# A change to a kernel

A Trainium2 kernel in raw Bass. Each change is traced through the code before it is run; then its result is given, and at the end why.

## The inputs

From the reference program:

~~~python
kernel_name = 'mk_seq_postln_d1_jaxref_r4_c38f5d'
~~~

The reference program's inputs, by name, type and shape:

~~~text
L0_attn_q: float32 [8, 1024, 256]
L0_attn_in_proj_weight: float32 [768, 256]
L0_attn_in_proj_bias: float32 [768]
L0_attn_out_w: float32 [256, 256]
L0_attn_out_b: float32 [256]
L0_attn_rel_pe: float32 [129, 16]
L0_ffn_w1: float32 [1024, 256]
L0_ffn_b1: float32 [1024]
L0_ffn_w2: float32 [256, 1024]
L0_ffn_b2: float32 [256]
~~~

## The kernel

This version passes the check below. Parts that the changes do not touch are left out, as marked.

~~~python
from contextlib import ExitStack
import concourse.bass as bass
from concourse import mybir
F32 = mybir.dt.float32
F32R = mybir.dt.float32r
ALU = mybir.AluOpType
ACT = mybir.ActivationFunctionType
AX_X = mybir.AxisListType.X
P = 128
TERM_Q = (0, 0, 1)
TERM_K = (1, 0, 0)
TERMS = len(TERM_Q)
PARTS = 2
def flat(ap, offset, dims):
    return bass.AP(tensor=ap.tensor, offset=ap.offset + offset, ap=[list(d) for d in dims])
def over(ap, count, at):
    dims = [list(d) for d in ap.ap]
    return bass.AP(tensor=ap.tensor, offset=ap.offset, ap=dims[:at] + [[0, count]] + dims[at:])
def post_ln_block(nc, x, w_in, b_in, w_out, b_out, rel, w1, b1, w2, b2, out):
    B, T, E = x.shape
    R, D = rel.shape
    H = E // D
    HID = w1.shape[0]
    REACH = R // 2
    NT = T // P
    HG = 2
    NG = H // HG
    G = B * NG
    KE = E // P
    KH = HID // P
    VC = D + 1
    PAD = 32
    HALF = REACH
    ROWS = TERMS * D
    QROWS = ROWS + 2
    ROW_TILE = P // HG
    SLOTS = 4
    RIGHT = NT - 2
    KCOLS = (RIGHT + NT + 1) * P
    EPS = 1e-5
    assert R == P + 1 and QROWS <= ROW_TILE and KE == 2 and T == 1024
    outer = ExitStack()
    with outer:
        def sem_in(ctx, name):
            return ctx.enter_context(nc.semaphore(name))
        def sb_in(ctx, name, shape, dt):
            return ctx.enter_context(nc.sbuf_tensor(name, shape, dt))
        q_scr = nc.dram_tensor("q_scr", [PARTS, G, HG * D, T], F32).ap()
        k_scr = nc.dram_tensor("k_scr", [PARTS, G, HG * D, KCOLS], F32).ap()
        v_scr = nc.dram_tensor("v_scr", [G, P, NT * HG * VC], F32).ap()
        BAND_ROW = 3 * P
        band_scr = nc.dram_tensor("band_scr", [SLOTS * HG * NT * P + 1, BAND_ROW], F32).ap()
        o_scr = nc.dram_tensor("o_scr", [B, H, 2, PAD, T // 2], F32).ap()
        inverse_scr = nc.dram_tensor("inverse_scr", [B * T // 512, H, 512], F32).ap()
# ... lines 55 to 65 left out
        TOK = 512
        TT = TOK // P
        HM = P // D
        SPREAD = P // H
        EARLY = 2
# ... lines 71 to 86 left out
        def load_queries(eng, i, c):
            for h in range(HG):
                r0 = h * ROW_TILE
                part = [q_scr[p, i * SLOTS + c, h * D:(h + 1) * D] for p in range(PARTS)]
                eng.dma_start(queries[r0:r0 + 2 * D, c % SLOTS].bitcast(F32),
                              over(part[0], 2, 0)).then_inc(s_q[c % SLOTS], 16)
                eng.dma_start(queries[r0 + 2 * D:r0 + 3 * D, c % SLOTS].bitcast(F32),
                              part[1]).then_inc(s_q[c % SLOTS], 16)
        def load_heads(sp, it, raw):
            a, b = it % EARLY, it // EARLY
            weights = o_scr[b, :, a, D, :]
            sp.dma_start(sums[:, a], weights.rearrange("h (c t) -> h c t", c=SPREAD)).then_inc(s_sums[a], 16)
            for m in range(KE):
                sp.dma_start(raw[:, a, m], o_scr[b, m * HM:(m + 1) * HM, a, 0:D, :]).then_inc(s_heads[a], 16)
        def load_residual(sp, it, raw):
            sp.dma_start(raw[:, it % EARLY], x_rows[it * TOK:(it + 1) * TOK, :]
                         .rearrange("(j p) e -> p j e", p=P)).then_inc(s_xin[it % EARLY], 16)
        def spread_inverse(sp, it, wide):
            a = it % EARLY
            sp.wait_ge(s_rec, it + 1)
            sp.dma_start(inverse_scr[it].rearrange("h (c t) -> h c t", c=SPREAD), inverse[:, a]).then_inc(s_invw[a], 16)
            sp.wait_ge(s_invw[a], 16 * (it // EARLY + 1))
            for m in range(KE):
                sp.dma_start(wide[:, a, m], over(inverse_scr[it, m * HM:(m + 1) * HM, :], D, 1)).then_inc(s_inv[a], 16)
        def invert(dve, it):
            a = it % EARLY
            dve.wait_ge(s_sums[a], 16 * (it // EARLY + 1))
            if it >= EARLY:
                dve.wait_ge(s_invw[a], 16 * (it // EARLY))
            nc.vector.reciprocal(inverse[:, a], sums[:, a]).then_inc(s_rec, 1)
        with ExitStack() as ctx:
            def sb(name, shape, dt):
                return sb_in(ctx, name, shape, dt)
            def sem(name):
                return sem_in(ctx, name)
# ... lines 122 to 129 left out
            bank = [ctx.enter_context(nc.psum_tensor(f"bank{i}", [P, 512], F32)) for i in range(8)]
# ... lines 131 to 169 left out
            PRODUCTS = 12
            token = sb("token", [P, 2], F32)
            STORES = 2 * PARTS + PARTS + 1
            s_passed = sem("waits_passed1")
            s_turned = sem("x_turned")
            s_job = sem("product_ready")
# ... lines 176 to 180 left out
            def key_pieces(half):
                if half == 0:
                    return [(0, HALF, RIGHT * P, bk_right), (HALF, 512, RIGHT * P, bk_left), (2 * P, 512, -2 * P, bk_right)]
                return [(0, 512, RIGHT * P + 512, bk_left), (0, 512, 512 - 2 * P, bk_right)]
# ... lines 185 to 199 left out
            FIRST_SIGN, LAST_JOB = 5, len(jobs) - 1
            block = ctx.enter_context(nc.Block())
            @block.sync
            def _(sp):
# ... lines 204 to 224 left out
                with sp.Fori(0, B // 2) as i:
                    for a in range(2):
                        b = i * 2 + a
                        def rows_of(scr, c):
                            return scr[c, bass.ds(b * NG, NG)].rearrange("g r t -> (g r) t").rearrange(
                                "(m p) t -> p m t", p=P)
                        sp.wait_ge(s_lo, b * 8 + 12)
                        sp.sem_inc(s_passed, 1)
                        for c in range(PARTS):
                            sp.dma_start(rows_of(k_scr, c)[:, :, 0:KCOLS - P],
# ... lines 235 to 238 left out
                        sp.wait_ge(s_vev, b * 4 + 8)
                        sp.sem_inc(s_passed, 1)
                        sp.dma_start(v_scr[bass.ds(b * NG, NG)].rearrange("g p c -> p g c"),
                                     v_s[:, a].rearrange("p g n h d -> p g (n h d)")).then_inc(s_store[a], 16)
                        sp.wait_ge(s_lo, b * 8 + 16)
                        sp.sem_inc(s_passed, 1)
                        for c in range(PARTS):
                            sp.dma_start(rows_of(q_scr, c), q_parts[:, a, c].bitcast(F32)).then_inc(s_store[a], 16)
# ... lines 247 to 253 left out
                def evacuate(n):
                    src, dst = jobs[n]
                    act.wait_ge(s_tr, n + 1)
                    nc.scalar.activation(dst, bank[n % 8][:, 0:len(src) * P], ACT.Copy).then_inc(s_eva, 1)
# ... lines 258 to 331 left out
                def evacuate(n):
                    src, dst = jobs[n]
                    dve.wait_ge(s_tr, n + 1)
                    nc.vector.tensor_copy(dst, bank[n % 8][:, 0:len(src) * P]).then_inc(s_evd, 1)
# ... lines 336 to 363 left out
                        def low_part(dst, src, hi, bias):
                            return nc.vector.scalar_tensor_tensor(out=dst, in0=src, scalar=bias, in1=hi.bitcast(F32),
                                                                  op0=ALU.add, op1=ALU.subtract)
# ... lines 367 to 380 left out
                                    bank[j][:, n * E:(n + 1) * E].rearrange("p (g h d) -> p g h d", g=NG, h=HG),
                                    bv_row[:].rearrange("p (g h d) -> p g h d", g=NG, h=HG), ALU.add)
                            last.then_inc(s_vev, 1)
                        for m in range(2):
                            for half in range(2):
                                n = m * 2 + half
                                col = slice(half * 512, (half + 1) * 512)
                                dve.wait_ge(s_hi, b * 8 + (n + 5))
                                low_part(q_parts[:, a, 1, m, col], bank[4 + n][:, :], q_parts[:, a, 0, m, col],
                                         bq_col[:, m:m + 1]).then_inc(s_lo, 1)
                evacuate(FIRST_SIGN)
                dve.wait_ge(s_sgn, 2)
                for j in range(2):
                    nc.vector.tensor_tensor_reduce(out=w2_s[:, j, :], in0=w2_s[:, j, :], in1=sgn2[:, j, :],
                                                   scale=1.0 / HID, scalar=0.0, op0=ALU.mult, op1=ALU.add,
                                                   accum_out=alpha2[:, j:j + 1]).then_inc(s_dve, 1)
                dve.wait_ge(s_dve, 5)
                for j in range(2):
                    nc.vector.tensor_copy(alpha2_wide[:, j, :], over(alpha2[:, j], P, 1)).then_inc(s_src, 1)
                for n in range(FIRST_SIGN + 2, len(jobs), 2):
                    evacuate(n)
                for j in range(KH):
                    nc.vector.tensor_tensor_reduce(out=w1_s[:, j, :], in0=w1_s[:, j, :], in1=sgn1[:, j, :],
                                                   scale=1.0 / E, scalar=0.0, op0=ALU.mult, op1=ALU.add,
                                                   accum_out=alpha1[:, j:j + 1])
            @block.tensor
            def _(pe):
                def turn_weights(n):
                    src, dst = jobs[n]
                    for j, a in enumerate(src):
                        last = nc.tensor.transpose(bank[n % 8][:, j * P:(j + 1) * P], a, ident[:])
                    last.then_inc(s_tr, 1)
                pe.wait_ge(s_set, 2)
                pe.wait_ge(s_two, 16)
                pe.wait_ge(s_repeat, 1)
                nc.tensor.matmul(bank[4][:, 0:2], repeat[:], rel_two[:],
                                 start=True, stop=True).then_inc(s_spread, 1)
                pe.wait_ge(s_win, 16)
                for n in range(4):
                    turn_weights(n)
                pe.wait_ge(s_dve, 1)
                pe.wait_ge(s_wout, 16)
                turn_weights(4)
                pe.wait_ge(s_eva, 3)
                pe.wait_ge(s_evd, 2)
                with pe.Fori(0, B // 2) as i:
                    for a in range(2):
                        b = i * 2 + a
                        job = 0
                        def free_bank():
                            if job < 4:
                                pe.wait_ge(s_vev, b * 4 + (job + 1))
                            elif job < 8:
                                pe.wait_ge(s_lo, b * 8 + (job + 1))
                            elif job < 12:
                                pe.wait_ge(s_xev, b * 4 + (job - 7))
                            else:
                                pe.wait_ge(s_lo, b * 8 + (job - 3))
                            return bank[job % 8]
                        pe.wait_ge(s_x[a], i * 16 + 16)
                        for half in range(2):
                            for kt in range(KE):
                                dst = free_bank()
                                for j in range(4):
                                    last = nc.tensor.transpose(dst[:, j * P:(j + 1) * P],
                                                               x_s[:, a, half * 4 + j, kt * P:(kt + 1) * P], ident[:])
                                last.then_inc(s_turned, 1)
                                job += 1
                        pe.wait_ge(s_xev, b * 4 + 4)
                        for what in (1, 2, 0):
                            if what == 2:
                                for n0 in range(0, NT, 2):
                                    dst = free_bank()
                                    for n in (n0, n0 + 1):
                                        for kt in range(KE):
                                            last = nc.tensor.matmul(dst[:, (n - n0) * E:(n - n0 + 1) * E],
                                                                    xT[:, a, kt, n * P:(n + 1) * P],
                                                                    wT[:, kt, 2 * E:3 * E],
                                                                    start=(kt == 0), stop=(kt == KE - 1))
                                    last.then_inc(s_job, 1)
                                    job += 1
                                continue
                            shift = HALF if what == 0 else 0
                            for m in range(2):
                                for half in range(2):
                                    dst = free_bank()
                                    for kt in range(KE):
                                        c0 = shift + half * 512
                                        last = nc.tensor.matmul(dst[:, :],
                                                                wT[:, kt, what * E + m * P:what * E + (m + 1) * P],
                                                                xT[:, a, kt, c0:c0 + 512],
                                                                start=(kt == 0), stop=(kt == KE - 1))
                                    last.then_inc(s_job, 1)
                                    job += 1
                pe.wait_ge(s_w, 16 * 2)
                pe.wait_ge(s_lo, 8 * B + 8)
                for n in range(FIRST_SIGN, len(jobs)):
                    if n == FIRST_SIGN:
                        pe.wait_ge(s_sgn, 1)
                    if n == FIRST_SIGN + 4:
                        pe.wait_ge(s_sgn, 2)
                    if n == LAST_JOB:
                        pe.wait_ge(s_src, 2)
                    if n >= 12:
                        pe.wait_ge(s_evd if n % 2 else s_eva, (n - 8) // 2 + 1)
                    turn_weights(n)
        with ExitStack() as ctx:
            def sb(name, shape, dt):
                return sb_in(ctx, name, shape, dt)
            def sem(name):
                return sem_in(ctx, name)
            QT = 4
            UNITS = 2 * NT
            CH = NT
            NM = NT // 2
            LOOK_AHEAD = 24
            BAND_STEPS = 3
            BANDS_OUT = 4
            NARROW = P + 2
            BY_ACT = 10
            PROBS = 8
            LOWEST = -3.0e38
            RING = 3
            LOOPS = (G - 4) // SLOTS
            FIRST, LAST = 1, 1 + LOOPS * SLOTS
            VCOLS = NT * HG * VC
            LOADS = 2 * HG
            READS = (2, 1, 1, 3)
            assert NT == 2 * QT and LAST <= G - 3
            keys = sb("keys", [P, SLOTS, KCOLS], F32R)
            values = sb("values", [P, SLOTS, VCOLS + P // 4], F32)
            band_all = sb("band_all", [P, 2 * P + SLOTS * NT * HG * 2 * P], F32)
            no_band = band_all[:, 0:2 * P]
            band = band_all[:, 2 * P:].rearrange("p (a m h e c) -> p a m h e c", a=SLOTS, m=NM, h=HG, e=2)
            band_out = carried[:].rearrange("p (a h e c) -> p a h e c", a=BANDS_OUT, h=HG, e=2)
            early_raw = band[:, 0, 0:NM // 2].rearrange("p m h e c -> p (m h e c)").rearrange(
                "p (a m t) -> p a m t", a=EARLY, m=KE)
            early_wide = band[:, 0, NM // 2:NM].rearrange("p m h e c -> p (m h e c)").rearrange(
                "p (a m t) -> p a m t", a=EARLY, m=KE)
            early_x = band[:, 1, 0:NM // 2].rearrange("p m h e c -> p (m h e c)").rearrange(
                "p (a t e) -> p a t e", a=EARLY, t=TT)
            probs = sb("probs", [P, PROBS, HG, 512], F32)
            partial_max = sb("partial_max", [P, 2, HG, QT, 2], F32)
            row_max = sb("row_max", [P, HG, 2, QT], F32)
            negative = sb("negative", [P, HG, 2, QT], F32)
            negative_parts = sb("negative_parts", [P, HG, PARTS, 2, QT], F32)
            zero = sb("zero", [P, HG, 2, QT], F32)
            minus_max = sb("minus_max", [HG * PARTS * NT, P], F32R)
            weighted_s = sb("weighted_s", [P, 2, 512], F32)
            ones = sb("ones", [2, 512], F32)
            token = sb("token2", [P, 2], F32)
            weigh_ps = [ctx.enter_context(nc.psum_tensor(f"weigh_ps{a}", [P, HG, 512], F32)) for a in range(2)]
            ring_ps = ctx.enter_context(nc.psum_tensor("ring_ps", [P, RING, 512], F32))
            sum_ps = ctx.enter_context(nc.psum_tensor("sum_ps", [P, 512], F32))
            s_set = sem("constants_set")
            s_one = sem("ones_in")
            s_k = [sem(f"keys_in{a}") for a in range(SLOTS)]
            s_v = [sem(f"values_in{a}") for a in range(SLOTS)]
            s_bp = sem("band_product_ready")
            s_be = sem("band_product_read")
            s_bf = sem("band_ends_filled")
            s_bw = [sem(f"band_written{a}") for a in range(BANDS_OUT)]
            s_b = [sem(f"band_in{m}") for m in range(NM)]
            s_look = sem("look_ready")
            s_seen = sem("look_read")
            s_rm = sem("row_max_ready")
            s_neg = sem("minus_max_ready")
            s_passed = sem("waits_passed")
            s_mm = sem("minus_max_split")
            s_turn = sem("minus_max_turned")
            s_tc = sem("minus_max_copied")
            s_min = [sem(f"minus_max_in{a}") for a in range(SLOTS)]
            s_sc = sem("scores_ready")
            s_pr = sem("probs_ready")
            s_av = sem("weighted_block_ready")
            s_ws = sem("weighted_sum_copied")
            s_ho = [sem(f"weighted_sum_stored{a}") for a in range(2)]
            def looks_at(step, u):
                return 0 <= step * UNITS + u + LOOK_AHEAD < G * UNITS
            TURN_AT = 10
            def turns_at(step, u):
                return u == TURN_AT and 0 <= step + 1 < G
            def bands_at(step, m):
                return 0 <= band_index(step, m) < G * NT
            def look_index(step, u):
                return step * UNITS + u + LOOK_AHEAD
            def band_index(step, m):
                return (step + BAND_STEPS) * NT + m - QT
            def turn_index(step, u):
                return step + 1
            def weighed(m):
                return (2 * m + 1, 2 * m) if m > QT else (2 * m, 2 * m + 1)
            def position(step, m, part):
                return step * UNITS + 2 * m + part
            START = BAND_STEPS
            slot_of, before = {}, {}
            look_heads = {}
            weigh_of, weigh_before = {}, {}
            LOOK_SLOTS = (((0, 1), (2, 0)), ((1, 2), (0, 2)))
            weighs = 0
            in_slot, in_weigh = [None] * RING, [None] * 2
            def occupy(what, slot):
                slot_of[what], before[what] = slot, in_slot[slot]
                in_slot[slot] = what
            for step in range(-START, G):
                for m in range(NT):
                    for u in (2 * m, 2 * m + 1):
                        if turns_at(step, u):
                            occupy(("turn", turn_index(step, u)), 1)
                        if looks_at(step, u):
                            n = look_index(step, u)
                            look_heads[n] = (1, 0) if u % 2 == 0 and (m % 2 == 0) != turns_at(step, u) else (0, 1)
                            slots = LOOK_SLOTS[m % 2][u % 2]
                            for h in look_heads[n]:
                                occupy(("look", HG * n + h), slots[h])
                    for what, filled in ((("scores", position(step, m, 0)), step >= 0),
                                         (("band", band_index(step, m)), bands_at(step, m)),
                                         (("scores", position(step, m, 1)), step >= 0)):
                        if filled:
                            weigh_of[what], weigh_before[what] = weighs % 2, in_weigh[weighs % 2]
                            in_weigh[weighs % 2] = what
                        weighs += 1
            def cnt(i, per_step, value):
                return i * (SLOTS * per_step) + value
            def key_tile(n, tile):
                return RIGHT + n if n <= tile + 1 else n - 2
            block = ctx.enter_context(nc.Block())
            def load_keys(eng, i, c):
                for h in range(HG):
                    r0 = h * ROW_TILE
                    part = [k_scr[p, i * SLOTS + c, h * D:(h + 1) * D] for p in range(PARTS)]
                    eng.dma_start(keys[r0:r0 + D, c % SLOTS].bitcast(F32), part[1]).then_inc(s_k[c % SLOTS], 16)
                    eng.dma_start(keys[r0 + D:r0 + 3 * D, c % SLOTS].bitcast(F32),
                                  over(part[0], 2, 0)).then_inc(s_k[c % SLOTS], 16)
            def load_values(eng, i, c):
                eng.dma_start(values[:, c % SLOTS, 0:VCOLS], v_scr[i * SLOTS + c]).then_inc(s_v[c % SLOTS], 16)
            def band_base(c, m):
                return (c % SLOTS * NM + m) * HG * 2 * P * BAND_ROW + P
            @block.sync
            def _(sp):
                def write_bands(i, n):
                    c, m = n // NM, n % NM
                    if n < BY_ACT:
                        sp.wait_ge(s_be, 2 * n + 2)
                    else:
                        sp.wait_ge(s_bf, cnt(i, NM, n + 1 - BY_ACT))
                    sp.dma_start(flat(band_scr, band_base(c, m), [[BAND_ROW, P], [P * BAND_ROW, HG * 2], [1, 2 * P]]),
                                 band_out[:, n % BANDS_OUT].rearrange("p h e c -> p (h e) c")
                                 ).then_inc(s_bw[n % BANDS_OUT], 16)
                def load_minus_max(i, step):
                    c = step + 1
                    sp.wait_ge(s_tc, cnt(i, 1, c + 1))
                    for h in range(HG):
                        r0 = h * ROW_TILE + ROWS
                        rows = queries[r0:r0 + PARTS, c % SLOTS, :].bitcast(F32)
                        sp.dma_start(rows.rearrange("r (a p) -> r a p", a=NT),
                                     minus_max[h * PARTS * NT:(h + 1) * PARTS * NT, :].bitcast(F32)
                                     .rearrange("r (a p) -> r a p", a=1)).then_inc(s_min[c % SLOTS], 16)
                def store_sums(i, c):
                    sp.wait_ge(s_ws, cnt(i, 1, c + 1))
                    rows = o_scr.rearrange("b h g r t -> (b h g r) t")
                    sp.dma_start(rows[bass.ds((i * SLOTS + c) * P, P)], weighted_s[:, c % 2]).then_inc(s_ho[c % 2], 16)
                def unit(i, step, u):
                    m = u // 2
                    if turns_at(step, u):
                        load_minus_max(i, step)
                    if u == 5 and step > 0:
                        store_sums(i, step - 1)
                    if u % 4 == 3:
                        chunk = band_index(step, m) // 2
                        if 0 <= chunk < G * NM:
                            write_bands(i, chunk)
                sp.wait_ge(s_set, 5)
                for h in range(HG):
                    row = keys[h * ROW_TILE + ROWS:h * ROW_TILE + QROWS].bitcast(F32)
                    sp.dma_start(flat(row, 0, [row.ap[0], [P, SLOTS * KCOLS // P], [1, P]]),
                                 flat(ones[:], 0, [ones[:].ap[0], [0, SLOTS * KCOLS // P], [1, P]])
                                 ).then_inc(s_one, 16)
                for step in range(-START, FIRST):
                    for u in range(UNITS):
                        unit(0, step, u)
                with sp.Fori(0, LOOPS) as i:
                    for k in range(SLOTS):
                        for u in range(UNITS):
                            unit(i, FIRST + k, u)
                for step in range(LAST, G):
                    for u in range(UNITS):
                        unit(0, step, u)
                    if step == G - 2:
                        sp.wait_ge(s_sc, 2 * UNITS * (G - 3))
                        for a in range(2):
                            sp.wait_ge(s_ho[a], 16 * (NG // 2 + 1))
                        for it in range(EARLY):
                            load_heads(sp, it, early_raw)
                        for it in range(EARLY):
                            spread_inverse(sp, it, early_wide)
                        sp.wait_ge(s_sc, 2 * UNITS * (G - 2))
                        for it in range(EARLY):
                            load_residual(sp, it, early_x)
                store_sums(0, G - 1)
                for a in range(2):
                    sp.wait_ge(s_ho[a], 16 * (G // 2 + 1))
            @block.gpsimd
            def _(pool):
                def read_bands(i, n):
                    c, m = n // NM, n % NM
                    pool.wait_ge(s_bw[n % BANDS_OUT], cnt(i, 16 * NM // BANDS_OUT, 16 * (n // BANDS_OUT + 1)))
                    pool.sem_inc(s_passed, 1)
                    def read(e, c0, c1, offset):
                        pool.dma_start(band[:, c % SLOTS, m, :, e, c0:c1],
                                     flat(band_scr, band_base(c, m) + e * P * BAND_ROW + offset,
                                          [[BAND_ROW - 1, P], [2 * P * BAND_ROW, HG], [1, c1 - c0]])
                                     ).then_inc(s_b[m], 16)
                    if m == 0:
                        read(0, HALF, 2 * P, HALF)
                        read(1, 0, 2 * P, 0)
                    elif m == NM - 1:
                        read(0, 0, 2 * P, 0)
                        read(1, 0, P, 0)
                        read(1, P, P + HALF, 2 * P)
                    else:
                        pool.dma_start(band[:, c % SLOTS, m].rearrange("p h e c -> p (h e) c"),
                                     flat(band_scr, band_base(c, m), [[BAND_ROW - 1, P], [P * BAND_ROW, HG * 2], [1, 2 * P]])
                                     ).then_inc(s_b[m], 16)
                def minus_maxima(i, step):
                    c = step + 1
                    pool.wait_ge(s_rm, cnt(i, 2, 2 * c + 2))
                    nc.gpsimd.tensor_tensor(negative[:], zero[:], row_max[:], ALU.subtract)
                    nc.gpsimd.tensor_tensor(negative_parts[:, :, 0].bitcast(F32R), zero[:], row_max[:],
                                            ALU.subtract).then_inc(s_neg, 1)
                    pool.wait_ge(s_neg, cnt(i, 1, c + 1))
                    nc.gpsimd.tensor_tensor(negative_parts[:, :, 1], negative[:], negative_parts[:, :, 0],
                                            ALU.subtract).then_inc(s_mm, 1)
                def fill_ends(i, step, quarter):
                    n = (step + BAND_STEPS) * NM + quarter - 2
                    if BY_ACT <= n < G * NM:
                        pool.wait_ge(s_be, cnt(i, NT, 2 * n + 2))
                        pool.sem_inc(s_passed, 1)
                        tiles = 1 if n % NM == NM - 1 else 2
                        out = band_out[:, n % BANDS_OUT, :, 0:tiles]
                        last = None
                        for e in range(tiles):
                            end = out[:, :, e, P]
                            last = nc.gpsimd.tensor_copy(out[:, :, e, NARROW:2 * P],
                                                         flat(end, 0, [end.ap[0], end.ap[1], [0, P - 2]]))
                        last.then_inc(s_bf, 1)
                def read_chunk(i, step, quarter):
                    chunk = (step + BAND_STEPS) * NM + quarter - 3
                    if 0 <= chunk < G * NM:
                        read_bands(i, chunk)
                def step_of(i, step):
                    if 0 <= step and step + 3 < G:
                        if step > 0:
                            pool.wait_ge(s_sc, cnt(i, 2 * UNITS, step * 2 * UNITS))
                        load_queries(pool, i, step + 3)
                    read_chunk(i, step, 0)
                    fill_ends(i, step, 0)
                    if 0 <= step and step + 3 < G:
                        if step > 0:
                            pool.wait_ge(s_av, cnt(i, NT, step * NT))
                        load_keys(pool, i, step + 3)
                        load_values(pool, i, step + 3)
                    fill_ends(i, step, 1)
                    if 0 <= step + 1 < G:
                        minus_maxima(i, step)
                    read_chunk(i, step, 1)
                    if step == -2:
                        load_queries(pool, 0, 2)
                    fill_ends(i, step, 2)
                    read_chunk(i, step, 2)
                    if step == -2:
                        load_keys(pool, 0, 1)
                        load_values(pool, 0, 0)
                    fill_ends(i, step, 3)
                    read_chunk(i, step, 3)
                    if step == -1:
                        load_keys(pool, 0, 2)
                        load_values(pool, 0, 1)
                        load_values(pool, 0, 2)
                for a in range(2):
                    nc.gpsimd.memset(token[:, a:a + 1], 0.0).then_inc(s_ho[a], 16)
                load_keys(pool, 0, 0)
                nc.gpsimd.memset(no_band, 0.0).then_inc(s_set, 1)
                nc.gpsimd.memset(ones[:], 1.0).then_inc(s_set, 1)
                nc.gpsimd.memset(zero[:], 0.0).then_inc(s_set, 1)
                nc.gpsimd.memset(band[:, :, 0, :, 0, 0:HALF], 0.0).then_inc(s_set, 1)
                nc.gpsimd.memset(band[:, :, NM - 1, :, 1, P + HALF:2 * P], 0.0).then_inc(s_set, 1)
                nc.gpsimd.memset(values[:, :, VCOLS:], 0.0).then_inc(s_set, 1)
                pool.wait_ge(s_set, 6)
                for step in range(-START, FIRST):
                    step_of(0, step)
                with pool.Fori(0, LOOPS) as i:
                    for k in range(SLOTS):
                        step_of(i, FIRST + k)
                for step in range(LAST, G):
                    step_of(0, step)
                for it in range(EARLY):
                    pool.wait_ge(s_heads[it], 16 * KE)
                    pool.wait_ge(s_inv[it], 16 * KE)
                    nc.gpsimd.tensor_tensor(heads[:, it], early_raw[:, it], early_wide[:, it], ALU.mult).then_inc(s_hn, 1)
                for it in range(EARLY):
                    pool.wait_ge(s_xin[it], 16)
                    nc.gpsimd.tensor_tensor(x_bo[:, it], early_x[:, it], over(bo_row[:], TT, 1), ALU.add).then_inc(s_xb, 1)
            @block.scalar
            def _(act):
                def copy_sums(i, c):
                    act.wait_ge(s_av, cnt(i, NT, (c + 1) * NT))
                    act.wait_ge(s_ho[c % 2], cnt(i, 8, 16 * (c // 2 + 1)))
                    nc.scalar.activation(weighted_s[:, c % 2], sum_ps[:], ACT.Copy).then_inc(s_ws, 1)
                def copy_band(i, n):
                    chunk, e = n // 2, n % 2
                    act.wait_ge(s_bp, cnt(i, NT, n + 1))
                    if e == 0 and chunk >= BANDS_OUT:
                        act.wait_ge(s_bw[chunk % BANDS_OUT], cnt(i, 16 * NM // BANDS_OUT, 16 * (chunk // BANDS_OUT)))
                    product, kept = weigh_ps[weigh_of["band", n]], band_out[:, chunk % BANDS_OUT, :, e]
                    width = 2 * P if n % NT == NT - 1 else NARROW
                    if chunk < BY_ACT and width == NARROW:
                        end = product[:, :, P]
                        nc.scalar.activation(kept[:, :, NARROW:2 * P], flat(end, 0, [end.ap[0], end.ap[1], [0, P - 2]]),
                                             ACT.Copy)
                    nc.scalar.activation(kept[:, :, 0:width], product[:, :, 0:width], ACT.Copy).then_inc(s_be, 1)
                def copy_turned(i, n):
                    act.wait_ge(s_turn, cnt(i, 1, n + 1))
                    nc.scalar.activation(minus_max[:], ring_ps[0:HG * PARTS * NT, slot_of["turn", n], 0:P],
                                         ACT.Copy).then_inc(s_tc, 1)
                def expo(i, step, m, part):
                    at = position(step, m, part)
                    u = weighed(m)[part]
                    act.wait_ge(s_sc, cnt(i, 2 * UNITS, 2 * (at + 1)))
                    nc.scalar.activation(probs[:, u % PROBS], weigh_ps[weigh_of["scores", at]][:],
                                         ACT.Exp).then_inc(s_pr, 1)
                def pair(i, step, m):
                    if turns_at(step, 2 * m):
                        copy_turned(i, turn_index(step, 2 * m))
                    if step >= 0:
                        expo(i, step, m, 0)
                    if m == 1 and step > 0:
                        copy_sums(i, step - 1)
                    if bands_at(step, m):
                        copy_band(i, band_index(step, m))
                    if step >= 0:
                        expo(i, step, m, 1)
                for step in range(-START, FIRST):
                    for m in range(NT):
                        pair(0, step, m)
                with act.Fori(0, LOOPS) as i:
                    for k in range(SLOTS):
                        for m in range(NT):
                            pair(i, FIRST + k, m)
                for step in range(LAST, G):
                    for m in range(NT):
                        pair(0, step, m)
                copy_sums(0, G - 1)
            @block.vector
            def _(dve):
                def look(i, n):
                    c, li = n // UNITS, n % UNITS
                    tile, half = li // 2, li % 2
                    g, e = tile // QT, tile % QT
                    if half == 0:
                        reads = 16 * READS[tile // 2]
                        if tile % 2 == 0:
                            dve.wait_ge(s_b[tile // 2], cnt(i, reads, (c + 1) * reads))
                            dve.sem_inc(s_passed, 1)
                        dve.wait_ge(s_look, cnt(i, HG * UNITS, HG * (n + 1)))
                        first, second = slot_of["look", HG * n], slot_of["look", HG * n + 1]
                        nc.vector.reduce_max(partial_max[:, g, :, e, 0], ring_ps[:, first:second + 1],
                                             AX_X).then_inc(s_seen, HG)
                        if li % NT == 0 and n > 0:
                            row_maxima(i, n)
                        return
                    for h in range(HG):
                        dve.wait_ge(s_look, cnt(i, HG * UNITS, HG * n + h + 1))
                        dve.sem_inc(s_passed, 1)
                        mine = band[:, c % SLOTS, tile // 2, h, tile % 2]
                        bias = flat(no_band, 0, [mine.ap[0], [mine.offset - no_band.offset, 2], [1, 2 * P]])
                        both = ring_ps[:, slot_of["look", HG * n + h]].rearrange("p (a c) -> p a c", a=2)
                        nc.vector.tensor_tensor_reduce(out=both, in0=both, in1=bias, scale=1.0, scalar=LOWEST,
                                                       op0=ALU.add, op1=ALU.max, accum_out=partial_max[:, g, h, e, 1:2]
                                                       ).then_inc(s_seen, 1)
                def row_maxima(i, n):
                    g = (n // NT - 1) % 2
                    dve.wait_ge(s_seen, cnt(i, HG * UNITS, HG * n))
                    nc.vector.tensor_reduce(row_max[:, :, g], partial_max[:, g], AX_X, ALU.max).then_inc(s_rm, 1)
                def unit(i, step, u):
                    if looks_at(step, u):
                        look(i, look_index(step, u))
                    if look_index(step, u) == G * UNITS:
                        row_maxima(i, G * UNITS)
                dve.wait_ge(s_set, 5)
                for step in range(-START, G):
                    for u in range(UNITS):
                        unit(0, step, u)
                for it in range(EARLY):
                    invert(dve, it)
            @block.tensor
            def _(pe):
                def query_rows(c, h, rows, c0, c1):
                    return queries[h * ROW_TILE:h * ROW_TILE + rows, c % SLOTS, c0:c1]
                def key_rows(c, h, rows, c0, c1):
                    return keys[h * ROW_TILE:h * ROW_TILE + rows, c % SLOTS, c0:c1]
                def wait_for(i, reader):
                    if reader:
                        kind, n = reader
                        if kind == "look":
                            pe.wait_ge(s_seen, cnt(i, HG * UNITS, seen_count(n)))
                        elif kind == "turn":
                            pe.wait_ge(s_tc, cnt(i, 1, n + 1))
                        elif kind == "scores":
                            pe.wait_ge(s_pr, cnt(i, UNITS, n + 1))
                        else:
                            pe.wait_ge(s_be, cnt(i, NT, n + 1))
                def seen_count(n):
                    return n // HG * HG + HG if n // HG % 2 == 0 else n + 1
                def ring_bank(i, what):
                    wait_for(i, before[what])
                    return ring_ps[:, slot_of[what]]
# ... lines 898 to 912 left out
                def look(i, n, h):
                    c, li = n // UNITS, n % UNITS
                    tile, half = li // 2, li % 2
                    if li == 0 and h == look_heads[n][0]:
                        pe.wait_ge(s_k[c % SLOTS], i * (16 * LOADS) + 16 * LOADS * (c // SLOTS + 1))
                    dst = ring_bank(i, ("look", HG * n + h))
                    c0 = (tile + half * QT) * P
                    nc.tensor.matmul(dst, query_rows(c, h, ROWS, tile * P, (tile + 1) * P),
                                     key_rows(c, h, ROWS, c0, c0 + 512), start=True, stop=True,
                                     tile_position=(h * ROW_TILE, 0)).then_inc(s_look, 1)
                def turn_max(i, n):
                    pe.wait_ge(s_mm, cnt(i, 1, n + 1))
                    dst = ring_bank(i, ("turn", n))
                    nc.tensor.transpose(dst[0:HG * PARTS * NT, 0:P],
                                        negative_parts[:].rearrange("p h c g t -> p (h c g t)"),
                                        ident[:]).then_inc(s_turn, 1)
# ... lines 929 to 962 left out
                def weighted(i, c, n):
                    pe.wait_ge(s_pr, cnt(i, UNITS, c * UNITS + 2 * n + 2))
                    if n == 0:
                        pe.wait_ge(s_v[c % SLOTS], i * 16 + 16 * (c // SLOTS + 1))
                        if c > 0:
                            pe.wait_ge(s_ws, cnt(i, 1, c))
                    for h in range(HG):
                        for g in range(2):
# ... lines 971 to 975 left out
                def lagging(i, step, m):
                    if m >= 2 and step >= 0:
                        weighted(i, step, m - 2)
                    elif step > 0:
                        weighted(i, step - 1, NT - 2 + m)
                def products(i, step, m, part):
                    looked = looks_at(step, 2 * m + part)
                    n = look_index(step, 2 * m + part)
                    first = look_heads[n][0] if looked else 0
                    if looked:
                        look(i, n, first)
                    if step >= 0:
                        weigh(step, m, part, 1 - first)
                        weigh(step, m, part, first)
                    if looked:
                        look(i, n, 1 - first)
# ... lines 992 to 1018 left out
        with ExitStack() as ctx:
            def sb(name, shape, dt):
                return sb_in(ctx, name, shape, dt)
            def sem(name):
                return sem_in(ctx, name)
            IT = B * T // TOK
            HALVES = 2
            SKIPS = 4
            assert KH == 2 * TT and T == 2 * TOK and IT >= 4 and TT == 2 * HALVES
            inverse_wide = sb("inverse_wide", [P, 2, KE, TOK], F32)
            heads_raw = sb("heads_raw", [P, 2, KE, TOK], F32)
# ... lines 1030 to 1049 left out
            att_ps = ctx.enter_context(nc.psum_tensor("att_ps", [P, TT, E], F32))
            turn_ps = ctx.enter_context(nc.psum_tensor("turn_ps", [P, KE, TOK], F32))
            hid_ps = [ctx.enter_context(nc.psum_tensor(f"hid_ps{a}", [P, TOK], F32)) for a in range(2)]
            out_ps = ctx.enter_context(nc.psum_tensor("out_ps", [P, TT, E], F32))
# ... lines 1054 to 1081 left out
            def _(sp):
                for it in range(EARLY, IT):
                    sp.wait_ge(s_rec, it - 1)
                    sp.wait_ge(s_xb, it - 1)
                    sp.wait_ge(s_hn, it - 1)
                    load_heads(sp, it, heads_raw)
                    load_residual(sp, it, x_in)
                    spread_inverse(sp, it, inverse_wide)
            @block.gpsimd
            def _(pool):
                def divide(it):
                    a = it % 2
                    pool.wait_ge(s_heads[a], 32 * (it // 2 + 1))
                    pool.wait_ge(s_inv[a], 32 * (it // 2 + 1))
                    if it >= 2:
                        pool.wait_ge(s_att, it - 1)
                    nc.gpsimd.tensor_tensor(heads[:, a], heads_raw[:, a], inverse_wide[:, a],
                                            ALU.mult).then_inc(s_hn, 1)
                def residual(it):
                    a = it % 2
                    pool.wait_ge(s_xin[a], 16 * (it // 2 + 1))
                    if it >= 2:
                        pool.wait_ge(s_y, it - 1)
                    nc.gpsimd.tensor_tensor(x_bo[:, a], x_in[:, a], over(bo_row[:], TT, 1), ALU.add).then_inc(s_xb, 1)
                def skip(it):
                    pool.wait_ge(s_x1, it + 1)
                    if it >= SKIPS:
                        pool.wait_ge(s_z, it - SKIPS + 1)
                    nc.gpsimd.tensor_tensor(x1_b2[:, it % SKIPS], x1[:, it % 2], over(b2_row[:], TT, 1),
                                            ALU.add).then_inc(s_x1b, 1)
                def add_skip(it):
                    pool.wait_ge(s_zp, HALVES * (it + 1))
                    pool.wait_ge(s_x1b, it + 1)
                    nc.gpsimd.tensor_tensor(z[:, it % 2], z[:, it % 2], x1_b2[:, it % SKIPS], ALU.add).then_inc(s_z, 1)
                def y_root(it):
                    pool.wait_ge(s_yv, it + 1)
                    if it >= 1:
                        pool.wait_ge(s_yd, it)
                    nc.gpsimd.tensor_tensor(y_var[:], y_mv[:, :, 1], over(eps_col[:, 0], TT, 1), ALU.add).then_inc(s_ye, 1)
                    pool.wait_ge(s_ye, it + 1)
                    if it >= 1:
                        pool.wait_ge(s_x1, it)
                    nc.gpsimd.tensor_tensor(y_rstd[:], y_var[:], minus_half[:], ALU.pow).then_inc(s_yd, 1)
                def z_root(it):
                    pool.wait_ge(s_zv, it + 1)
                    if it >= 1:
                        pool.wait_ge(s_zd, it)
                    nc.gpsimd.tensor_tensor(z_var[:], z_mv[:, :, 1], over(eps_col[:, 0], TT, 1), ALU.add).then_inc(s_ze, 1)
                    pool.wait_ge(s_ze, it + 1)
                    if it >= 1:
                        pool.wait_ge(s_fin, it)
                    nc.gpsimd.tensor_tensor(z_rstd[:], z_var[:], minus_half[:], ALU.pow).then_inc(s_zd, 1)
# ... lines 1134 to 1154 left out
            def _(dve):
                def scale(it, half):
                    dve.wait_ge(s_ff, HALVES * it + half + 1)
                    if it >= 2 and half == 0:
                        dve.wait_ge(s_fin, it - 1)
                    t = slice(half * HALVES, (half + 1) * HALVES)
                    nc.vector.tensor_tensor(z[:, it % 2, t], out_ps[:, t], over(alpha2_row[:], TT // HALVES, 1),
                                            ALU.mult).then_inc(s_zp, 1)
                def low_part(it, j):
                    count = it * KH + (j + 1)
                    dve.wait_ge(s_g, count)
                    if j == 0 and it >= 2:
                        dve.wait_ge(s_ff, HALVES * (it - 1))
                    nc.vector.tensor_tensor(hidden[:, it % 2, 1, j], gelu[:, j % 2], hidden[:, it % 2, 0, j].bitcast(F32),
                                            ALU.subtract).then_inc(s_lo, 1)
                def split_x1T(it):
                    dve.wait_ge(s_xh, it + 1)
                    nc.vector.tensor_tensor(x1T[:, it % 2, 1], turn_ps[:], x1T[:, it % 2, 0].bitcast(F32),
                                            ALU.subtract).then_inc(s_x1T, 1)
                def add_residual(it):
                    dve.wait_ge(s_att, it + 1)
                    dve.wait_ge(s_xb, it + 1)
                    if it >= 1:
                        dve.wait_ge(s_x1, it)
                    nc.vector.tensor_tensor(y[:], att_ps[:], x_bo[:, it % 2], ALU.add).then_inc(s_y, 1)
                def y_statistics(it):
                    dve.wait_ge(s_y, it + 1)
                    for t in range(TT):
                        last = nc.vector.bn_stats(y_stats[:, t, :], y[:, t])
                    last.then_inc(s_ys, 1)
                    dve.wait_ge(s_ys, it + 1)
                    for t in range(TT):
                        last = nc.vector.bn_aggr(y_mv[:, t, :], y_stats[:, t, :])
                    last.then_inc(s_yv, 1)
                def normalize_y(it):
                    dve.wait_ge(s_yd, it + 1)
                    if it >= 2:
                        dve.wait_ge(s_turn, it - 1)
                        dve.wait_ge(s_x1b, it - 1)
                    for t in range(TT):
                        last = nc.vector.tensor_scalar(x1[:, it % 2, t], y[:, t], y_mv[:, t, 0:1], y_rstd[:, t:t + 1],
                                                       ALU.subtract, ALU.mult)
                    last.then_inc(s_x1, 1)
                def z_statistics(it):
                    dve.wait_ge(s_z, it + 1)
                    for t in range(TT):
                        last = nc.vector.bn_stats(z_stats[:, t, :], z[:, it % 2, t])
                    last.then_inc(s_zs, 1)
                    dve.wait_ge(s_zs, it + 1)
                    for t in range(TT):
                        last = nc.vector.bn_aggr(z_mv[:, t, :], z_stats[:, t, :])
                    last.then_inc(s_zv, 1)
                def z_shift_of(it):
                    dve.wait_ge(s_zd, it + 1)
                    if it >= 1:
                        dve.wait_ge(s_fin, it)
                    nc.vector.scalar_tensor_tensor(out=z_shift[:], in0=z_mv[:, :, 0], scalar=-1.0, in1=z_rstd[:],
                                                   op0=ALU.mult, op1=ALU.mult).then_inc(s_shift, 1)
# ... lines 1213 to 1249 left out
            def _(act):
                def gelus(it, js):
                    for j in js:
                        count = it * KH + (j + 1)
                        act.wait_ge(s_h, count)
                        if count > 2:
                            act.wait_ge(s_lo, count - 2)
                        if j == 0 and it >= 2:
                            act.wait_ge(s_ff, HALVES * (it - 1))
                        nc.scalar.activation(gelu[:, j % 2], hid_ps[j % 2][:], ACT.Gelu, bias=b1_col[:, j:j + 1],
                                             scale=alpha1[:, j:j + 1])
                        nc.scalar.activation(hidden[:, it % 2, 0, j], hid_ps[j % 2][:], ACT.Gelu,
                                             bias=b1_col[:, j:j + 1], scale=alpha1[:, j:j + 1]).then_inc(s_g, 1)
                def copy_turned(it):
                    act.wait_ge(s_turn, it + 1)
                    nc.scalar.activation(x1T[:, it % 2, 0], turn_ps[:], ACT.Copy).then_inc(s_xh, 1)
                def finish(it):
                    a = it % 2
                    act.wait_ge(s_shift, it + 1)
                    if it >= 2:
                        act.wait_ge(s_out[a], 16 * (it // 2))
                    for t in range(TT):
                        last = nc.scalar.activation(fin[:, a, t], z[:, a, t], ACT.Identity, bias=z_shift[:, t:t + 1],
                                                    scale=z_rstd[:, t:t + 1])
                    last.then_inc(s_fin, 1)
                def store(it):
                    a = it % 2
                    act.wait_ge(s_fin, it + 1)
                    act.dma_start(out_rows[it * TOK:(it + 1) * TOK, :].rearrange("(j p) e -> p j e", p=P),
                                  fin[:, a]).then_inc(s_out[a], 16)
# ... lines 1280 to 1294 left out
            def _(pe):
# ... lines 1296 to 1306 left out
                def turn(it):
                    pe.wait_ge(s_x1, it + 1)
                    if it >= 1:
                        pe.wait_ge(s_x1T, it)
                    for kt in range(KE):
                        for t in range(TT):
                            last = nc.tensor.transpose(turn_ps[:, kt, t * P:(t + 1) * P],
                                                       x1[:, it % 2, t, kt * P:(kt + 1) * P], ident[:])
                    last.then_inc(s_turn, 1)
# ... lines 1316 to 1326 left out
                def layer2(it, t, c):
                    if c == 0:
                        if t == 0:
                            pe.wait_ge(s_g, (it + 1) * KH)
                        if t % HALVES == 0 and it >= 1:
                            pe.wait_ge(s_zp, HALVES * (it - 1) + t // HALVES + 1)
                    elif t == 0:
                        pe.wait_ge(s_lo, (it + 1) * KH)
                    for j in range(KH):
                        last = nc.tensor.matmul(out_ps[:, t], hidden[:, it % 2, c, j, t * P:(t + 1) * P], sign2T[:, j],
                                                start=(c == 0 and j == 0), stop=(c == 1 and j == KH - 1))
                    if c == 1 and t % HALVES == HALVES - 1:
                        last.then_inc(s_ff, 1)
                project(0)
                turn(0)
                project(1)
                for it in range(IT + 1):
                    for j in range(KH):
                        if it < IT:
                            layer1(it, j)
                        if it + 2 < IT and j % 2:
                            project(it + 2, tiles=range(j // 2, j // 2 + 1))
                        if 0 <= it - 1:
                            layer2(it - 1, j // 2, j % 2)
                        if j == 4 and it + 1 < IT:
                            turn(it + 1)
_INS = ['L0_attn_q', 'L0_attn_in_proj_weight', 'L0_attn_in_proj_bias', 'L0_attn_out_w', 'L0_attn_out_b',
        'L0_attn_rel_pe', 'L0_ffn_w1', 'L0_ffn_b1', 'L0_ffn_w2', 'L0_ffn_b2']
_OUTS = [((8, 1024, 256), 'float32')]
def kernel(**inputs):
# ... lines 1357 to 1362 left out
    for name in _INS:
        a = _np.ascontiguousarray(inputs[name])
        arrays[f"in_{name}_dram"] = a
        args.append(nc.dram_tensor(f"in_{name}_dram", a.shape, _mybir.dt.from_np(a.dtype), kind="ExternalInput").ap())
    for i, (shape, dtype) in enumerate(_OUTS):
        dt = _mybir.dt.from_np(_np.dtype(dtype))
        args.append(nc.dram_tensor(f"out_{i}_dram", shape, dt, kind="ExternalOutput").ap())
# ... lines 1370 to 1374 left out
~~~

## The check

Each version is built for the chip and then run in the instruction-level simulator with its race detector on. The run must end, and the outputs must be finite and agree with the reference within bounds. A version can fail by a data race, a semaphore race, a deadlock, NaN or inf, wrong values, a read of memory that it has not written, or a refusal by the build. The simulator fills memory that was never written with NaN and refuses most reads of bytes that still belong to an earlier tile. The race detector takes semaphore waits and drains, with what follows from them, as order. Queue order serves between TensorE's matmuls and transposes, except in the row-tile case below; on another engine it does not order a compute instruction's write after an earlier compute instruction's read, whatever the distance. It also counts as data races, when nothing orders them, two engines on one PSUM bank and 32-partition quadrant, reads included; two matmuls from different row tiles of one tiling mode into one bank and quadrant; and two Pool instructions in which different Q7 cores both read or both write the same 16 partitions, the cores being counted from each operand's start partition. A wait on an engine's compute instruction covers its earlier compute instructions. Most reads of SBUF or PSUM bytes last written under another tensor's name are refused, padding included.

## Change 1, to the kernel above

~~~diff
--- before.py
+++ after.py
@@ -493,7 +493,7 @@
             UNITS = 2 * NT
             CH = NT
             NM = NT // 2
-            LOOK_AHEAD = 24
+            LOOK_AHEAD = 22
             BAND_STEPS = 3
             BANDS_OUT = 4
             NARROW = P + 2
@@ -557,7 +557,7 @@
             s_ho = [sem(f"weighted_sum_stored{a}") for a in range(2)]
             def looks_at(step, u):
                 return 0 <= step * UNITS + u + LOOK_AHEAD < G * UNITS
-            TURN_AT = 10
+            TURN_AT = 12
             def turns_at(step, u):
                 return u == TURN_AT and 0 <= step + 1 < G
             def bands_at(step, m):
@@ -726,6 +726,8 @@
                         last.then_inc(s_bf, 1)
                 def read_chunk(i, step, quarter):
                     chunk = (step + BAND_STEPS) * NM + quarter - 3
+                    if step <= 0 and chunk >= NM:
+                        pool.wait_ge(s_seen, HG * (4 * (chunk - NM) + 1))
                     if 0 <= chunk < G * NM:
                         read_bands(i, chunk)
                 def step_of(i, step):
@@ -741,12 +743,12 @@
                         load_keys(pool, i, step + 3)
                         load_values(pool, i, step + 3)
                     fill_ends(i, step, 1)
-                    if 0 <= step + 1 < G:
-                        minus_maxima(i, step)
                     read_chunk(i, step, 1)
                     if step == -2:
                         load_queries(pool, 0, 2)
                     fill_ends(i, step, 2)
+                    if 0 <= step + 1 < G:
+                        minus_maxima(i, step)
                     read_chunk(i, step, 2)
                     if step == -2:
                         load_keys(pool, 0, 1)
~~~

### Trace

1. Hunks in order. `LOOK_AHEAD` 24→22: every look (ring_ps, s_look, s_seen, s_b waits) is issued two units later. `TURN_AT` 10→12: turn (ring slot 1, s_turn, s_tc, s_min) moves to m=6. `read_chunk`: a Pool wait on s_seen, only for `step <= 0 and chunk >= NM`. `minus_maxima` moves from before `read_chunk(…, 1)` to after `fill_ends(…, 2)` (s_rm, s_neg, s_mm).

2. Sizes. QROWS = 3D+2 ≤ 64, and the 128-row store of `o_scr` fits D=16: H=16, NG=8, G=64, UNITS=16, LOOPS=15, LAST=61. Position p = 16·step+u; look number = p+22.

3. Do the ring slots still suit the reduce? 22 is even, so even u stays half 0. Even u uses slots (0,1) or (1,2), always adjacent and ascending, and `slots[h]` is indexed by head. `ring_ps[:, first:second + 1]` stays two banks.

4. Does the turn at u=12 collide in slot 1? m=6 gives look slots (0,1), and the head order becomes (0,1), so head 1 in slot 1 is second and waits on s_tc. The turn waits for the u=10 look, head 0 in slot 1, through s_seen. Closed by `wait_for(i, before[what])`.

5. Is row_max ready and kept? Maxima of c=s+1 come with look 16(s+2), at step s, u=10, before the turn at u=12. The next write of row_max is at look 16(s+2)+8, step s+1, u=2. Its s_look follows the turn on TensorE, which waited s_mm. TensorE matmuls complete in program order, so the Pool reads are over.

6. Can the moved or new Pool waits deadlock? Step -2, chunk 4: s_seen≥2, look 0 at p=-22, needing only chunk 0. Step -1, chunks 5 to 8: 10, 18, 26, 34; looks 4 to 16 at p=-18 to -6. Look 16 needs chunk 4 (read at step -2) and keys 1 (loaded at step -2). `minus_maxima(-1)` needs that same look and precedes the turn at p=-4. Step 0: 42, 50, 58, 66 at p=-2, 2, 6, 10, with the turn at 12 and keys 2 already loaded. At a middle step, look 16(s+2) needs chunk 4s+8, read at the end of step s-1. No cycle appears in the printed lines.

7. What is the new wait for? Chunk k and chunk k-4 both increment `s_b[m]`. DVE waits for chunk k-4 at look 4(k-4), now at p=4k-38. If chunk k's DMA is issued before that wait has passed, its increments can meet it. The Trainium skill states that two DMAs in flight on one semaphore can let a wait pass before the first has landed, and that they are not ordered with each other.

8. For step ≥ 1 what replaces it? For quarters 1, 2 and 3, `fill_ends` for chunk k+1 comes first. It waits s_be for band 2k+3, two m later, whose preceding looks waited s_seen past p=4k-38. Those close.

9. Quarter 0 reads before `fill_ends(i, step, 0)`. Step 1: chunk 13, so look 36 (c=2, tile 2) waits `s_b[1]`≥48, at p=14 (step 0, u=14). Pool has passed fill of chunk 13 (band 27, m=7), `minus_maxima(0)` (look 32), and s_sc≥32.

10. Does s_sc≥32 imply that look 36's wait passed? The 32nd score is unit 15's second `weigh`. `products` issues look first, then both weighs, then the other look. At u=15 the slots are (0,2), head 0 first in slot 0. Its previous holder is u=13's head 1, so TensorE waited only for look 35. Head 1 in slot 2 waits for look 36, but it is issued after the weighs. The wait therefore falls one look short. With 24 the guarded look was at u=12, which the look-35 class of wait covered.

11. Other paths: s_bw[1] for chunk 13 derives from s_be of band 27, with TensorE at m=7 and only looks of u=12 and 13 confirmed. s_tc is from u=12. Nothing printed confirms chunk 9's DMA otherwise, as s_rm stops at look 32. `weigh`, `pair` and `turn_bands` are partly left out; no unseen wait is assumed.

12. The same gap recurs at every later step: chunk 4s+9 against look 16s+20. At step 61 it is chunk 253 against look 996. The band slots differ (c=3 against c=2), so the bytes themselves are not overwritten early.

13. Weighing: shapes, ring and deadlock checks close. The open place is the `s_b[1]` increment of chunk 13 with no order after DVE's wait for chunk 9, since the new wait stops at step 0. A semaphore race is the forecast, met at step 1; an unseen TensorE wait could still close it.

Verdict before the run: it fails with a semaphore race (chance of passing: 36 in 100).

### Result

The version failed with a semaphore race.

~~~text
SemaphoreRace: Pool (I-1261) increments semaphore 166:band_in1 from 48 to 64 and is not ordered after DVE (I-2555)'s wait for it >= 48, which can be met by Pool (I-1180) (incremented it to 48) and also by this update: on hardware the wait may pass after either.
~~~

## Trying a fix

Steps 9 to 13 found it: Pool's 48 to 64 on band_in1 is chunk 13, DVE's wait for 48 is chunk 9. `if step <= 0 and chunk >= NM:` set it off. The repair must extend that `s_seen` wait to later steps, loop-counted and bounded by the last chunk.

~~~diff
--- before.py
+++ after.py
@@ -727,6 +727,6 @@
                 def read_chunk(i, step, quarter):
                     chunk = (step + BAND_STEPS) * NM + quarter - 3
-                    if step <= 0 and chunk >= NM:
-                        pool.wait_ge(s_seen, HG * (4 * (chunk - NM) + 1))
+                    if NM <= chunk < G * NM:
+                        pool.wait_ge(s_seen, cnt(i, HG * UNITS, HG * (4 * (chunk - NM) + 1)))
                     if 0 <= chunk < G * NM:
                         read_bands(i, chunk)
~~~

`s_seen` at 2(4(chunk-4)+1) is raised only after DVE passed the `s_b` wait for chunk-4, so each read's increments follow it. Four chunks a step raise the count by 32, matching `cnt`. At step s the last wait needs unit 10's look, before the turn at 12 and with chunk 4s+8 already read, so no deadlock shows. The bound avoids looks past 1023. The risk left is a second fault in unprinted `weigh` or turn lines. Chance of passing: 88 in 100.

The patched version passed the check.

The run confirms that the loop-counted, bounded `s_seen` wait clears the message and does not deadlock; the patched version was not run on a chip. It cures the fault and keeps both shifted constants. The try's "set it off" names the wrong line: `LOOK_AHEAD = 22` opened the gap, and `if step <= 0 and chunk >= NM:` only fails to close it after step 0. Quarter 0 alone needed it after step 0: in the other quarters `fill_ends` or `minus_maxima` already gave the order. The forecast's "unprinted `weigh` or turn lines" guessed at left-out lines, though `turn_max` is printed.

## Why change 1 failed

For a wait for at least a count, a later increment that it did not count but that could also meet it must come after the wait, or after the increments that it counted. The rule comes from the check. The Trainium skill's DMA page gives the same reason: early engine completions of a second DMA can fill the first one's count.

Before the change the guarded look sat at u=12, and the slot wait on u=13's look (37) covered it before the scores that Pool counts.

On a chip DVE could read stale band bytes. The two reads are a whole step apart, so that is likely rare; not run.

The trace in hindsight. The forecast was right, with the right cause. Steps 9 and 10 decided it.

Step 8 is false at one edge: "For quarters 1, 2 and 3, `fill_ends` for chunk k+1 comes first". For k=255 (step 61, quarter 2), chunk 256 is not below `G * NM`, so no fill wait exists. `minus_maxima`, through look 1008, covers look 1004 there.

Step 10's "the look-35 class of wait covered" holds only if it is read as the slot wait on u=13's look: with 24 that is look 37.

The result settles step 13's doubt: no unseen TensorE wait closes the gap. The D=16, G=64 sizes were inferred. The patch also needs its bound on the last chunk: by the printed code, without it the last steps would have Pool wait for looks past 1023, which never come. That was not run.

To carry over. When a look-ahead constant changes, recompute for each DMA that reuses a semaphore which consumer wait, or which earlier DMA's completion, its issuing engine has confirmed. Do it per quarter of the loop, since the quarter that reads before its step's first fill wait is covered only by the slot waits that TensorE had passed by the end of the previous step's scores.
